# A change to a kernel

A Trainium2 kernel in raw Bass. Each change is traced through the code before it is run; then its result is given, and at the end why.

## The inputs

From the reference program:

~~~python
kernel_name = 'mk_hybrid_d1_jaxref_r8_52f1ac'
~~~

The reference program's inputs, by name, type and shape:

~~~text
L0_attn_a_x: float32 [1, 2048, 256]
L0_attn_a_Wq: float32 [256, 256]
L0_attn_a_bq: float32 [256]
L0_attn_a_Wk: float32 [64, 256]
L0_attn_a_bk: float32 [64]
L0_attn_a_Wv: float32 [64, 256]
L0_attn_a_bv: float32 [64]
L0_attn_a_Wo: float32 [256, 256]
L0_attn_a_bo: float32 [256]
L0_attn_b_Wq: float32 [256, 256]
L0_attn_b_Wk: float32 [256, 256]
L0_attn_b_Wv: float32 [256, 256]
L0_attn_b_Wo: float32 [256, 256]
L0_ffn_gate_W_packed: int32 [2048, 128]
L0_ffn_gate_scales: float32 [2048, 8]
L0_ffn_up_W_packed: int32 [2048, 128]
L0_ffn_up_scales: float32 [2048, 8]
L0_ffn_down_W_packed: int32 [256, 1024]
L0_ffn_down_scales: float32 [256, 64]
~~~

## The kernel

This version passes the check below. Parts that the changes do not touch are left out, as marked.

~~~python
from contextlib import ExitStack
import numpy as np
import concourse.bass as bass
from concourse import mybir
F32 = mybir.dt.float32
F32R = mybir.dt.float32r
I32 = mybir.dt.int32
BF16 = mybir.dt.bfloat16
ALU = mybir.AluOpType
ACT = mybir.ActivationFunctionType
AX = mybir.AxisListType
P = 128
S = 2048
D = 256
NB = S // P
KC = D // P
TW = 512
NT = S // TW
BT = TW // P
HD = 16
NHEAD = 16
GH = 4
NG = NHEAD // GH
QROWS = 3 * HD
HALF = 64
MAXROW = HALF - 1
MASKED = -1.0e30
F = 2048
NF = F // P
BLK = 32
EPS = 1e-5
SCALE = HD ** -0.5
VC = 32
WCH = 6 * P
class Tools:
# ... lines 36 to 45 left out
    def sem(self, name):
        return Tools.whole.enter_context(self.nc.semaphore(f"{name}_{self.at}"))
ONE = 1
def start_from_one(eng, sems):
    for sem in sems:
        eng.sem_inc(sem, ONE)
def hold(eng, per, sem, value):
    eng.wait_ge(sem, ONE + value)
# ... lines 54 to 73 left out
class Dequant:
    def __init__(self, t, carve, io, per):
        self.io, self.per = io, per
# ... lines 77 to 82 left out
        self.s_ld = [t.sem(f"s_dq_ld{i}") for i in range(2)]
        self.s_st = [t.sem(f"s_dq_st{i}") for i in range(2)]
        self.s_x, self.s_c, self.s_wv, self.s_hl = (t.sem(n) for n in ("s_dq_x", "s_dq_c", "s_dq_wv", "s_dq_hl"))
    def load(self, sp, j):
        n, b, io = j, j % 2, self.io
        if j >= 2:
            sp.wait_ge(self.s_x, j - 1)
        for m, w in enumerate(("gate", "up")):
            sp.dma_start(self.pk[b][:, m * P:(m + 1) * P],
                         io[w].rearrange("(n p) k -> n p k", p=P)[bass.ds(n, 1), :, :].rearrange("o p k -> p (o k)")).then_inc(self.s_ld[b], 16)
        sp.dma_start(self.pk[b][:, 2 * P:3 * P].rearrange("p (h k) -> p h k", h=2),
                     io["down"].rearrange("(h p) k -> p h k", p=P)[:, :, bass.ds(n * 64, 64)]).then_inc(self.s_ld[b], 16)
    def unpack(self, dve, j):
        b = j % 2
        dve.wait_ge(self.s_ld[b], 48 * (j // 2 + 1))
# ... lines 98 to 102 left out
    def transpose(self, pe, j, part, out):
        pe.wait_ge(self.s_wv, j + 1)
        for c in range(3):
            at = (3 * part + c) * P
            last = pe.transpose(out[:, c * P:(c + 1) * P], self.wv[:, at:at + P], self.per["ident"][:, :])
        return last
    def fetch(self, act, j, part, src):
        act.wait_ge(self.s_hl, j)
        return act.activation(self.wt[:, part * WCH // 2:(part + 1) * WCH // 2], src[:, 0:WCH // 2], ACT.Copy)
    def values(self, pool, s_f, count):
        flat = lambda x: x[:, :, :].rearrange("p n k -> p (n k)")
        r1, r2, mf, sf = self.r1[:, :], self.r2[:, :], self.mf[:, :], self.sf[:, :]
        CH = 8
        for j in range(NF):
            n, b = j, j % 2
            done = [0]
            def step(op):
                op.then_inc(self.s_c, 1)
# ... lines 121 to 126 stand in the diff
            done[0] += 1
            pool.tensor_scalar(r2, flat(self.mg), 6.0, 2.0, ALU.max, ALU.mult).then_inc(self.s_c, 1)
            done[0] += 1
            step(pool.tensor_scalar(sf, flat(self.sg), -1.0, 0.5, ALU.mult, ALU.add))
            step(pool.tensor_tensor(r1, r1, r2, ALU.add))
            step(pool.tensor_tensor(mf, mf, r1, ALU.add))
            step(pool.tensor_tensor(mf, mf, sf, ALU.mult))
            sc = self.per["scales"][:, bass.ds(n, 1), :].rearrange("p o s -> p (o s)")
            pool.tensor_tensor(self.wv[:, :].rearrange("p (s n) -> p s n", n=BLK),
                               self.mf[:, :].rearrange("p (s n) -> p s n", n=BLK),
                               sc.unsqueeze(2).to_broadcast([P, 24, BLK]), ALU.mult).then_inc(self.s_wv, 1)
            pool.wait_ge(s_f, count(j))
            if j >= 2:
                pool.wait_ge(self.s_st[b], 16 * (j // 2))
            pool.tensor_copy(self.st[b][:, 0, :], self.wt[:, :]).then_inc(self.s_c, 1)
            pool.wait_ge(self.s_c, (n + 1) * CH)
# ... lines 143 to 145 left out
            pool.dma_start(self.per["w_scr"][bass.ds(n, 1), :, :].rearrange("o p n -> p (o n)"),
                           self.st[b][:, :, :].bitcast(F32).rearrange("p a n -> p (a n)")).then_inc(self.s_st[b], 16)
        for b in range(2):
            pool.wait_ge(self.s_st[b], 16 * NF // 2)
class NormT:
    def __init__(self, nc, t, per, slots):
        self.nc, self.per, self.slots = nc, per, slots
        self.xnt = t.sb("xnt", [P, 2, KC, S], F32R)
        self.xn = t.sb("xn", [P, BT, D])
# ... lines 155 to 157 left out
        self.s_c, self.s_xn, self.s_t, self.s_h, self.s_l = (t.sem(n) for n in ("ln_c", "ln_xn", "ln_t", "ln_h", "ln_l"))
# ... lines 159 to 171 left out
    def scales(self, dve, tile):
# ... lines 173 to 176 left out
        c = slice(tile * BT, (tile + 1) * BT)
# ... lines 178 to 192 left out
    def turn(self, pe, blk):
        pe.wait_ge(self.s_xn, blk + 1)
        n = len(self.slots)
        if blk >= n:
            pe.wait_ge(self.s_l, blk - n + 1)
        for k in range(KC):
            op = pe.transpose(self.slots[blk % n][:, k, :], self.xn[:, blk % BT, k * P:(k + 1) * P], self.per["ident"][:, :])
        op.then_inc(self.s_t, 1)
    def part(self, hl, blk):
        return self.xnt[:, hl, :, blk * P:(blk + 1) * P]
    def high(self, act, blk):
        act.wait_ge(self.s_t, blk + 1)
        act.activation(self.part(0, blk), self.slots[blk % len(self.slots)][:, :, :], ACT.Copy).then_inc(self.s_h, 1)
    def low(self, dve, blk):
        dve.wait_ge(self.s_h, blk + 1)
        dve.tensor_tensor(self.part(1, blk), self.slots[blk % len(self.slots)][:, :, :], self.part(0, blk).bitcast(F32),
                          ALU.subtract).then_inc(self.s_l, 1)
    def wait_tile(self, eng, tile):
        eng.wait_ge(self.s_l, (tile + 1) * BT)
# ... lines 212 to 218 stand in the diff
def relayout(t, shared):
    return [[("RL", t, f, 0)] for f in range(3)] if shared else [[("RL", t, f, a) for a in range(2)] for f in range(2)]
def attention_plan(extra):
    order = [(g, t) for g in range(NG) for t in (range(NT) if g % 2 == 0 else range(NT - 1, -1, -1))]
    pairs = [("M", g, t, qb, p, c) for g, t in order for qb in range(BT) for p in range(2) for c in range(t + 1)]
    first, ends, total = [], [], 0
    for g, t in order:
        first.append(total)
        total += BT * GH * (t + 1)
        ends.append(total)
    def ahead(s):
        tail = len(order) - NT
        if s < first[1]:
            return min(ends[1], LEAD + (ends[1] - LEAD) * s // (first[1] - 6))
        for k in range(1, len(order) - 1):
            if first[k] <= s < first[k + 1] and (k < NT - 1 or k >= tail):
# ... lines 235 to 237 left out
    plan, made, rows, turns = [], 0, [], []
    def after(x):
        if x[3:6] == (BT - 1, 1, x[2]):
            rows.append([("R", x[1], x[2]), 2 if x[1:3] == (0, 0) else 4])
    def pass_rows():
        for r in list(rows):
            r[1] -= 1
            if r[1] < 0:
                plan.append(r[0])
                rows.remove(r)
    def both_halves():
        x = pairs[made // 2]
        plan.extend([x + (0,), x + (1,)])
        after(x)
        pass_rows()
        return made + 2
# ... lines 254 to 289 stand in the diff
            for h in range(GH):
                if done and h % 2 == 0:
                    at = done[2] - BT * done[1]
                    if at < 2 or h == (0 if at == BT - 1 else 2):
                        plan.append(("PV",) + done + (1 if at >= 2 else h // 2,))
                    if h:
                        pass_turns()
                    if h == 0 and at == BT - 1:
                        turns.append([("O",) + done[:2], 3])
                while rows and rows[0][0][1:] == (g, t):
                    pass_rows()
                due += later.get(s, [])
                if made % 2 == 0:
                    plan += due + [o for o, n in turns if n < 0]
                    due, turns = [], [o for o in turns if o[1] >= 0]
                plan.append(("S", g, t, kb, h))
                if made < ahead(s) or made % 2:
                    x = pairs[made // 2]
                    plan.append(x + (1 - h % 2,))
                    made += 1
                    if made % 2 == 0:
# ... lines 311 to 313 left out
                while made % 2 == 0 and made + 1 < ahead(s) - 1:
                    made = both_halves()
            if extra and chunk >= 0 and place == 6:
                plan.extend([("T", chunk, 0), ("T", chunk, 1)])
            late.append((g, t, kb))
            step += 1
    for done in late:
        for half in range(2):
            if half or done[2] - BT * done[1] < 2:
                plan.append(("PV",) + done + (half,))
    return order, plan + [o for o, _ in turns] + [("O",) + order[-1]]
class Heads:
    def __init__(self, t_, carves, per, layer):
        self.per, self.layer = per, layer
        self.shared = layer == "a"
        self.NKP = 1 if self.shared else 2
        self.VW = VC if self.shared else GH * VC
        self.qt = [c.take((2, S), F32R) for c in carves]
        self.kt = [c.take((self.NKP, S), F32R) for c in carves]
# ... lines 333 to 355 stand in the diff
        self.st = t.sb("ln_stats", [P, NB, 6])
        self.mv = t.sb("ln_meanvar", [P, NB, 2])
        self.sm = t.sb("ln_small", [P, 3, NB])
        self.s_c, self.s_xn = t.sem("ln_c"), t.sem("ln_xn")
        self.links = 0
    def chained(self, dve, op):
        self.links += 1
        op.then_inc(self.s_c, 1)
        dve.wait_ge(self.s_c, self.links)
    def stats(self, dve, tile):
        x, st, mv = self.per["x"], self.st, self.mv
        blocks = range(tile * BT, (tile + 1) * BT)
        for b in blocks:
            op = dve.bn_stats(st[:, b, :], x[:, b, :])
        self.chained(dve, op)
        for b in blocks:
            op = dve.bn_aggr(mv[:, b, :], st[:, b, :])
        self.chained(dve, op)
    def scales(self, dve, tile, end):
        c = slice(tile * BT, end * BT)
# ... lines 376 to 386 left out
def attention_block(nc, io, per, layer):
    rope = layer == "a"
    extra = rope
    with ExitStack() as ctx:
        t_ = Tools(nc, ctx)
        NPR = 4
        NSB = 3
        NV = NG if rope else NHEAD
        VN = NV * HD
# ... lines 396 to 400 left out
        heads = Heads(t_, [Carve(*unit), late], per, layer)
        shared, NKP = heads.shared, heads.NKP
        dq = Dequant(t_, late, io, per) if extra else None
# ... lines 404 to 406 left out
        nat = Carve(praw, None).take((3, D))
        nat_late = t_.sb("nat_late", [P, 4, D]) if rope else None
        xnt = [early.take((2, KC, TW), F32R) for _ in range(2)]
        xn = early.take((BT, D))
# ... lines 411 to 415 left out
        if rope:
            cos, sin = early.take((S,)), early.take((S,))
            bias, sign, bv = early.take((3, 2)), early.take((1,)), early.take((64,))
            wrot = early.take((2, KC, D + 64), F32R)
            ra, rb = ([early.take((TW,)) for _ in range(2)] for _ in range(2))
        mp = [t_.sb(f"chunk_max{i}", [P, BT, GH, NT]) for i in range(2)]
# ... lines 422 to 428 left out
        ps_s = [t_.ps(f"ps_s{i}", [P, TW]) for i in range(NSB)]
        ps_o = t_.ps("ps_o", [P, TW])
        qt, kt, vg = ([x[g % 2] for g in range(NG)] for x in (heads.qt, heads.kt, heads.vg))
        q_scr, k_scr, v_scr = per["q_scr"], per["k_scr"], per["v_scr_" + layer]
        x, wt = per["x"], per["wt_" + layer]
        s_ld = t_.sem("s_group_in")
        s_sel, s_pad = t_.sem("s_select"), t_.sem("s_key_pad")
        s_rf, s_rd, s_neg, s_s, s_e, s_pv, s_ot, s_rc = (t_.sem(n) for n in (
            "s_ring_full", "s_ring_done", "s_neg", "s_scores", "s_exp", "s_pv", "s_ot", "s_recip"))
        s_row = [t_.sem(f"s_max_row{u}") for u in range(2)]
        s_h, s_hi, s_vz, s_v0 = (t_.sem(n) for n in ("s_high", "s_part_hi", "s_v_zero", "s_v_first"))
        s_out = [t_.sem(f"s_part_out{i}") for i in range(NST)]
        s_vd = [t_.sem(f"s_v_out{i}") for i in range(2)]
        if rope:
            s_m, s_id, s_wrot, s_add, s_lo = (t_.sem(n) for n in ("s_memset", "s_ident", "s_w_rot", "s_rope_sum", "s_part_lo"))
            s_wl = [t_.sem(f"s_w_in{i}") for i in range(2)]
            s_x = [t_.sem(f"s_x_in{i}") for i in range(NT)]
            s_bias, s_rope, s_later = t_.sem("s_bias_in"), t_.sem("s_rope_in"), t_.sem("s_scales_in")
            s_bs, s_ra = t_.sem("s_bias_sign"), t_.sem("s_rope_a")
        NF_T, N_OUT = 3 if rope else 2, 16 * 2
        order, plan = attention_plan(extra)
        rank = {x: k for k, x in enumerate(order)}
# ... lines 451 to 456 left out
        ends = places([y for y in plan if second(y)])
        ringed = places(list(dict.fromkeys(y[:6] for y in plan if y[0] in ("M", "O", "W", "TU", "PJ", "VJ"))))
        scored, rows = places([y for y in plan if y[0] in scored_kinds]), places([y for y in plan if y[0] == "R"])
        pvs = places([y[:4] for y in plan if y[0] == "PV" and y[4] == 1])
        turned = places([y for y in plan if y[0] in ("W", "TU")])
        last_v = ringed[("VJ", NT - 1)] + 1
        def part_no(y):
            return y[1] * NF_T + y[2]
        half = [slice(HALF * h, HALF * (h + 1)) for h in range(2)]
        plain = [slice(HALF * h, HALF * h + MAXROW) for h in range(2)]
        shifted = half
        ident, above, below = per["half_ident"], per["above"], per["below"]
# ... lines 469 to 474 left out
        def weights_turned(g, slot):
            n = w_groups[g][1]
            return slot[:, :, :].rearrange("p a n -> p (a n)")[:, 0:n * D].rearrange("p (c k n) -> p c k n", c=n, k=KC)
# ... lines 478 to 490 left out
        def written(eng, t):
            for b in range(NST):
                eng.wait_ge(s_out[b], N_OUT * count_of(b, t))
            eng.wait_ge(s_vd[t % 2], 16 * (t // 2 + 1))
        def laid_out(t):
            return scored[relayout(t, shared)[-1][-1]] + 1
        def biases(eng):
            bq = io["bq"].rearrange("(g f i j o) -> f j g i o", f=2, i=HD, j=2, o=1)
# ... lines 499 to 509 left out
        def _(sp):
            if rope:
                def pairs(w):
                    return [io[w].rearrange("(g f r) d -> f g r d", f=2, r=2 * HD)[f, :, :, :] for f in range(2)]
# ... lines 514 to 524 left out
                for t in range(2, NT):
# ... lines 526 to 532 left out
            def scratch(t, f):
                cols = slice(t * TW, (t + 1) * TW)
# ... lines 535 to 537 left out
                scr = k_scr if f == NF_T - 1 else q_scr
                for a, part in enumerate((hi, lo)):
                    if rope:
                        skip, count = (HD, 64) if f == 2 else (2 * HD, P)
                        r0 = P * (f % 2)
                        dst, src = scr[a, r0 + skip:r0 + count, cols], part[b][skip:count, :]
                    else:
                        dst = scr[a, :, cols].rearrange("(h r) s -> r h s", h=2)[2 * HD:P, :, :]
                        src = part[b][2 * HD:P, :].rearrange("p (h s) -> p h s", h=2)
                    sp.dma_start(dst, src.bitcast(F32)).then_inc(s_out[b], 16)
            for y in plan:
                if y[0] == "PJ":
                    scratch(y[1], y[2])
                elif y[0] == "VJ":
                    t = y[1]
                    sp.wait_ge(s_rd, ringed[y] + 1)
                    sp.dma_start(v_scr[t * BT:(t + 1) * BT, :, heads.VW:].rearrange("b p n -> p b n"),
                                 vst[t % 2][:, :, heads.VW // VC:, :].rearrange("p b h d -> p b (h d)")).then_inc(s_vd[t % 2], 16)
                elif y[0] == "WL":
                    g = y[1]
                    if g > 1:
                        sp.wait_ge(s_rf, ringed[("W", g - 1)] + 1)
# ... lines 560 to 571 stand in the diff
                    sp.wait_ge(s_e, scored[y] + 1)
# ... lines 573 to 586 stand in the diff
        def _(pe):
            def slot(y):
                n = ringed[y[:6]]
                if n >= 2:
                    pe.wait_ge(s_rd, n - 1)
                return ring[n % 2]
            def bank(y):
                n = scored[y]
                if n >= NSB:
                    pe.wait_ge(s_e, n - NSB + 1)
                return ps_s[n % NSB]
            def parts(t, k, cols=slice(0, TW)):
                return xnt[t % 2][:, 0, k, cols], xnt[t % 2][:, 1, k, cols]
            def columns(w, k, at, n):
                return w[:, 0, k, at:at + n], w[:, 1, k, at:at + n]
            def warm(n):
                for _ in range(n):
                    pe.matmul(ps_s[NSB - 1][:, 0:2 * P], ident[:, 0, :], ident[:, :, :].rearrange("p a n -> p (a n)"),
                              start=True, stop=True)
            for y in plan:
                if y[0] == "F":
                    warm(y[1])
                elif y[0] == "W":
                    g = y[1]
                    if g == 0:
                        pe.wait_ge(s_id, 13)
                        warm(40)
                    pe.wait_ge(s_wl[min(g, 1)], w_landed[g])
                    out = slot(y)
                    dst = weights_turned(g, out)
                    first, n, _ = w_groups[g]
                    for c in range(n):
                        for k in range(KC):
                            op = pe.transpose(dst[:, c, k, :], (nat_late if g else nat)[:, c, k * P:(k + 1) * P], per["ident"][:, :])
                    op.then_inc(s_rf, 1)
                elif y[0] == "TU":
                    t = y[1]
                    out = tile_turned(slot(y))
                    for b in range(BT):
                        pe.wait_ge(ln.s_xn, t * BT + b + 1)
                        for k in range(KC):
                            op = pe.transpose(out[:, b, k, :], xn[:, b, k * P:(k + 1) * P], per["ident"][:, :])
                    op.then_inc(s_rf, 1)
                elif y[0] == "PJ":
                    _, t, f = y
                    if f == 0:
                        pe.wait_ge(s_rd, ringed[("TU", t)] + 1)
                    out = slot(y)
                    for a in range(2):
                        at, count = feats(f) if rope else ((2 * f + a) * P, P)
# ... lines 637 to 639 left out
                        for k in range(KC):
                            op = split3(pe, out[0:count, a, :], columns(w, k, at, count), parts(t, k), k == 0, k == KC - 1)
                    op.then_inc(s_rf, 1)
                elif y[0] == "VJ":
# ... lines 644 to 646 left out
                    for b in range(BT):
                        for k in range(KC):
                            op = split3(pe, v_block(out, b), parts(t, k, slice(b * P, (b + 1) * P)),
                                        columns(wt, k, at, VN), k == 0, k == KC - 1)
                    op.then_inc(s_rf, 1)
                elif y[0] == "RL":
# ... lines 653 to 659 left out
                    cols = slice(a * TW, (a + 1) * TW)
                    key = f == NF_T - 1
                    pe.matmul(out[:, :], sel[0:2 * HD, 3 if key else 0, :], lo[b][0:2 * HD, cols], start=True, stop=False)
                    pe.matmul(out[:, :], sel[0:2 * HD, 2 if key else 1, :], hi[b][0:2 * HD, cols],
                              start=False, stop=True).then_inc(s_s, 1)
                elif y[0] == "M":
                    _, g, t, qb, p, c, h = y
                    if (qb, p, c) == (0, 0, 0):
                        if g:
                            pe.wait_ge(s_ld, heads.n_load * g)
# ... lines 670 to 675 left out
                    op = pe.matmul(out[:, h, 0:w], qt[g][plain[h], p, q0:q0 + P],
                                   kt[g][plain[h], p % NKP, c * TW:c * TW + w], start=True, stop=c < t)
                    if c == t:
                        for a in range(2):
                            op = pe.matmul(out[:, h, w - P:w], ident[half[h], a, :], above[half[h], a, :],
# ... lines 681 to 683 left out
                elif y[0] == "R":
# ... lines 685 to 687 left out
                    for b in range(BT):
                        last = pe.transpose(out[0:GH, b * P:(b + 1) * P], neg[rank[g, t] % 2][:, b, :], per["ident"][:, :])
                    last.then_inc(s_s, 1)
                elif y[0] == "T":
                    dq.transpose(pe, y[1], y[2], bank(y)).then_inc(s_s, 1)
                elif y[0] == "S":
# ... lines 694 to 700 left out
                    op = pe.matmul(out[:, 0:TW - w0], kt[g][shifted[h % 2], (h // 2) % NKP, kb * P:(kb + 1) * P],
                                   qt[g][shifted[h % 2], h // 2, t * TW + w0:(t + 1) * TW],
                                   start=True, stop=not diagonal)
                    if diagonal:
                        for a in range(2):
                            op = pe.matmul(out[:, 0:P], ident[half[h % 2], a, :], below[half[h % 2], a, :],
                                           start=False, stop=a == 1)
                    op.then_inc(s_s, 1)
                elif y[0] == "PV":
# ... lines 710 to 713 left out
                    c = slice(max(width(t, kb), TW // 2 * part), TW // 2 * (part + 1))
                    n = pvs[y[:4]]
                    for h in range(GH):
                        v = vg[g][:, kb, 0:VC] if shared else vg[g][:, kb, h * VC:(h + 1) * VC]
                        last = pe.matmul(ps_o[32 * h:32 * h + VC, c], v, pr[n % NPR][:, h, c],
                                         start=kb == 0 and part == 0, stop=kb == BT * (t + 1) - 1)
                    if part:
                        last.then_inc(s_pv, 1)
                elif y[0] == "O":
# ... lines 723 to 725 left out
                    for b in range(BT):
                        last = pe.transpose(out[:, 0, b * P:(b + 1) * P], ot[:, b * P:(b + 1) * P], per["ident"][:, :])
                    last.then_inc(s_rf, 1)
        @block.scalar
        def _(act):
# ... lines 731 to 734 left out
            def rotated():
                act.wait_ge(s_rd, ringed[("W", 0)] + 1)
                for hl in range(2):
                    for k in range(KC):
                        for n, src, dst in ((D, 0, 0), (64, D, D)):
                            w = wt[:, hl, k, src:src + n].bitcast(F32).rearrange("p (i j) -> p i j", j=2)
                            r = wrot[:, hl, k, dst:dst + n].rearrange("p (i j) -> p i j", j=2)
# ... lines 742 to 744 left out
            for y in plan:
                if y[0] == "W":
                    act.wait_ge(s_rf, ringed[y] + 1)
                    act.activation(weights(y[1], 0), weights_turned(y[1], ring[ringed[y] % 2]), ACT.Copy).then_inc(s_h, 1)
                elif y[0] == "TU":
# ... lines 750 to 753 left out
                elif y[0] == "PJ":
# ... lines 755 to 758 left out
                    if rope:
                        count = feats(y[2])[1]
                        act.wait_ge(s_add, n + 1)
                        act.activation(hi[b][0:count, :], ra[n % 2][0:count, :], ACT.Copy).then_inc(s_hi, 1)
# ... lines 763 to 765 left out
                if y[0] in scored_kinds:
                    act.wait_ge(s_s, scored[y] + 1)
                    src = ps_s[scored[y] % NSB]
                if y[0] == "R":
# ... lines 770 to 772 left out
                    act.activation(row[k % 2][:, :], src[0:GH, :], ACT.Copy).then_inc(s_e, 1)
                elif y[0] == "T":
                    dq.fetch(act, y[1], y[2], src).then_inc(s_e, 1)
                elif y[0] == "RL":
                    _, t, f, a = y
                    cols = slice(t * TW, (t + 1) * TW)
                    if f < NF_T - 1:
                        dst = heads.qt[0][:, f if rope else a, cols]
                        act.activation(dst, src[:, :], ACT.Copy).then_inc(s_e, 1)
                    else:
                        if (t, a) == (0, 0):
                            act.wait_ge(s_pad, 1)
                        act.activation(heads.kt[0][:, a, cols], src[:, :], ACT.Identity, bias=pad[:, 0:1]).then_inc(s_e, 1)
                elif y[0] == "S":
                    _, g, t, kb, h = y
                    n = pvs[("PV", g, t, kb)]
                    w0 = width(t, kb)
                    if h == 0 and n >= NPR:
                        act.wait_ge(s_pv, n - NPR + 1)
                    act.activation(pr[n % NPR][:, h, w0:TW], src[:, 0:TW - w0], ACT.Exp, scale=SCALE).then_inc(s_e, 1)
                elif y[0] == "PV" and y[4] == 1 and y[3] == BT * (y[2] + 1) - 1:
                    act.wait_ge(s_pv, pvs[y[:4]] + 1)
                    k = rank[y[1:3]]
                    if k:
                        before = ("O",) + order[k - 1]
                        act.wait_ge(s_rf, ringed[before] + 1)
                    act.activation(ot[:, :], ps_o[:, :], ACT.Copy).then_inc(s_ot, 1)
        @block.gpsimd
        def _(pool):
            def masks():
                whole = per["ident"]
# ... lines 804 to 809 left out
                pool.memset(ident[:, :, :], 0.0).then_inc(s_m, 1)
                for dst, far in ((above, (0, 1)), (below, (1, 0))):
                    for a in range(2):
                        for h in range(2):
                            pool.memset(dst[:, a, h * HALF:(h + 1) * HALF], MASKED if (a, h) == far else 0.0).then_inc(s_m, 1)
                pool.wait_ge(s_m, 12)
                for a in range(2):
                    cols = slice(a * HALF, (a + 1) * HALF)
                    for h in range(2):
                        r = slice(h * HALF, (h + 1) * HALF)
                        pool.wait_ge(s_id, 1 + 3 * (2 * a + h))
                        pool.affine_select(out=ident[r, a, cols], in_=ident[r, a, cols],
                                           compare_op=ALU.not_equal, fill=1.0,
                                           base=0, pattern=[[-1, HALF]], channel_multiplier=1).then_inc(s_id, 1)
                        pool.affine_select(out=above[r, a, cols], in_=above[r, a, cols],
                                           compare_op=ALU.is_ge, fill=MASKED,
                                           base=0, pattern=[[-1, HALF]], channel_multiplier=1).then_inc(s_id, 1)
                        pool.affine_select(out=below[r, a, cols], in_=below[r, a, cols],
                                           compare_op=ALU.is_ge, fill=MASKED,
                                           base=0, pattern=[[1, HALF]], channel_multiplier=-1).then_inc(s_id, 1)
                pool.wait_ge(s_id, 13)
            def selections():
                picks = ((0, slice(0, 1), False), (1, slice(1, 3), False), (2, slice(0, 3, 2), True), (3, slice(1, 2), True))
                pool.memset(sel[:, :, :].bitcast(F32), 0.0).then_inc(s_sel, 1)
                pool.wait_ge(s_sel, 1)
                for i, js, key in picks:
                    dst = sel[0:2 * HD, i, :].rearrange("p (h j d) -> p h j d", h=2, d=HD)[:, :, js, :]
                    n = len(range(4)[js])
                    if key and shared:
                        src = per["ident"][0:2 * HD, 0:HD].unsqueeze(1).unsqueeze(1).to_broadcast([2 * HD, 2, n, HD])
                    else:
                        src = per["ident"][0:2 * HD, 0:2 * HD].rearrange("p (h d) -> p h d", h=2).unsqueeze(2).to_broadcast([2 * HD, 2, n, HD])
                    pool.tensor_copy(dst, src).then_inc(s_sel, 1)
                pool.tensor_tensor(pad[:, :], per["ident"][:, MAXROW:MAXROW + 1], per["ident"][:, P - 1:P], ALU.add).then_inc(s_pad, 1)
# ... lines 844 to 846 left out
            for i in range(2):
                pool.memset(vst[i][:, :, :, HD:HD + 1], 1.0).then_inc(s_vz, 1)
                pool.memset(vst[i][:, :, :, HD + 1:VC], 0.0).then_inc(s_vz, 1)
            if rope:
                biases(pool)
            for t in range(NT):
                if rope:
                    for f in range(NF_T):
                        n = part_no(("PJ", t, f))
                        count = feats(f)[1]
                        a, b = ra[n % 2][0:count, :], rb[n % 2][0:count, :]
                        pool.wait_ge(s_rd, ringed[("PJ", t, f)] + 1)
                        pool.tensor_tensor(a, a, b, ALU.add).then_inc(s_add, 1)
                        pool.wait_ge(s_hi, n + 1)
                        pool.tensor_tensor(lo[n % NST][0:count, :], a, hi[n % NST][0:count, :].bitcast(F32),
                                           ALU.subtract).then_inc(s_lo, 1)
                pool.wait_ge(s_rd, ringed[("VJ", t)] + 1)
                pool.tensor_copy(heads.vg[0][:, t * BT:(t + 1) * BT, :].rearrange("p b (h d) -> p b h d", d=VC),
                                 vst[t % 2][:, :, 0:heads.VW // VC, :]).then_inc(s_v0, 1)
            pool.wait_ge(s_rf, last_v)
            pool.wait_ge(s_rd, last_v)
            written(pool, NT - 2)
            written(pool, NT - 1)
            pool.wait_ge(s_e, laid_out(NT - 1))
# ... lines 871 to 876 stand in the diff
            def chunk_max(y, n):
                _, g, t, qb, p, c = y
                w = TW if c < t else (qb + 1) * P
                dve.tensor_reduce(mp[rank[y[1:3]] % 2][:, qb, 2 * p:2 * p + 2, c], ring[n % 2][:, :, 0:w], AX.X, ALU.max).then_inc(s_rd, 1)
            def tile_max(g, t):
                k = rows[("R", g, t)]
                if k >= 2:
                    dve.wait_ge(s_s, scored[("R",) + order[k - 2]] + 1)
                dve.tensor_reduce(neg[k % 2][:, :, :], mp[k % 2][:, :, :, 0:t + 1], AX.X, ALU.max, negate=True).then_inc(s_neg, 1)
            def normalize(g, t, n):
                o = ring[n % 2][:, 0, :].rearrange("p (q h d) -> p q h d", q=BT, h=GH)
                k = rank[g, t]
                dve.reciprocal(rc[k % 2][:, :].rearrange("p (q h) -> p q h", q=BT), o[:, :, :, HD]).then_inc(s_rc, 1)
                dve.wait_ge(s_rc, k + 1)
                dst = per["att"][:, t * BT:(t + 1) * BT, g * GH * HD:(g + 1) * GH * HD]
                dve.tensor_tensor(dst.rearrange("p b (h d) -> p b h d", h=GH), o[:, :, :, 0:HD],
                                  rc[k % 2][:, :].rearrange("p (q h) -> p q h", q=BT).unsqueeze(3).to_broadcast([P, BT, GH, HD]),
                                  ALU.mult).then_inc(s_rd, 1)
            def signed_bias():
                dve.wait_ge(s_bias, 16 * 13)
                for r, c in ((P, slice(0, 2)), (64, slice(2, 3))):
# ... lines 898 to 900 left out
            def rope_parts(y):
                _, t, f = y
                n, count = part_no(y), feats(f)[1]
                cols = slice(t * TW, (t + 1) * TW)
                src = ring[ringed[y] % 2]
# ... lines 906 to 911 left out
                dve.scalar_tensor_tensor(out=ra[n % 2][0:count, :], in0=src[0:count, 0, :], scalar=bias[0:count, f, 0:1],
                                         in1=cos[0:count, cols], op0=ALU.add, op1=ALU.mult).then_inc(s_ra, 1)
                dve.scalar_tensor_tensor(out=rb[n % 2][0:count, :], in0=src[0:count, 1, :], scalar=bias[0:count, f, 1:2],
                                         in1=sin[0:count, cols], op0=ALU.add, op1=ALU.mult).then_inc(s_rd, 1)
            for y in plan:
                n = ringed.get(y[:6])
                if y[0] == "LS":
# ... lines 919 to 921 left out
                elif y[0] == "LC":
                    ln.scales(dve, *y[1:])
                elif y[0] == "N":
                    if y[1]:
                        dve.wait_ge(s_rf, ringed[("TU", y[1] - 1)] + 1)
                    for b in range(BT):
                        ln.norm(dve, xn[:, b, :], y[1] * BT + b)
                elif y[0] == "W":
# ... lines 930 to 932 left out
                elif y[0] == "TU":
# ... lines 934 to 936 left out
                elif y[0] == "PJ" and rope:
                    rope_parts(y)
                elif y[0] == "PJ":
# ... lines 940 to 943 left out
                elif y[0] == "VJ":
# ... lines 945 to 951 left out
                    src = ring[n % 2][:, :, :].rearrange("p a n -> p (a n)")[:, 0:BT * VN].rearrange("p (b h d) -> p b h d", b=BT, d=HD)
                    dst = vst[t % 2][:, :, :, 0:HD]
                    if rope:
                        dve.tensor_tensor(dst, src, bv.rearrange("p (h d) -> p h d", d=HD).unsqueeze(1).to_broadcast([P, BT, NV, HD]),
                                          ALU.add).then_inc(s_rd, 1)
                    else:
                        dve.tensor_copy(dst, src).then_inc(s_rd, 1)
                elif y[0] == "X":
                    dq.unpack(dve, y[1])
                elif y[0] == "M" and y in ends:
# ... lines 962 to 966 left out
                elif y[0] == "O":
                    dve.wait_ge(s_rf, n + 1)
                    normalize(y[1], y[2], n)
def output_phase(nc, io, per, layer):
    wo = 3 * P if layer == "a" else 6 * P
    with ExitStack() as ctx:
        t = Tools(nc, ctx)
        ps = [t.ps(f"at_ps{i}", [P, KC, P]) for i in range(2)]
        po = [t.ps(f"o_ps{i}", [P, D]) for i in range(2)]
        at = [t.sb(f"att_t{i}", [P, 2, KC, P], F32R) for i in range(2)]
        s_t, s_h, s_l, s_o, s_x, s_b = (t.sem(n) for n in ("s_t", "s_h", "s_l", "s_o", "s_x", "s_b"))
        att, x, wt = per["att"], per["x"], per["wt_" + layer]
        block = ctx.enter_context(nc.Block())
        @block.tensor
        def _(pe):
            def turn(b):
                if b >= 2:
                    pe.wait_ge(s_l, b - 1)
                for k in range(KC):
                    last = pe.transpose(ps[b % 2][:, k, :], att[:, b, k * P:(k + 1) * P], per["ident"][:, :])
                last.then_inc(s_t, 1)
            turn(0)
            for b in range(NB):
# ... lines 990 to 994 left out
                for k in range(KC):
                    a = at[b % 2]
                    last = split3(pe, po[b % 2][:, :], (a[:, 0, k, :], a[:, 1, k, :]),
                                  (wt[:, 0, k, wo:wo + D], wt[:, 1, k, wo:wo + D]), k == 0, k == KC - 1)
# ... lines 999 to 1006 left out
        def add(dve, b):
            dve.wait_ge(s_o, b + 1)
            if layer == "a":
# ... lines 1010 to 1021 left out
        def _(pool):
            for b in range(NB if layer == "a" else 0):
                pool.tensor_tensor(x[:, b, :], x[:, b, :], per["bo"][:, :], ALU.add).then_inc(s_b, 1)
def mlp_phase(nc, io, per, store):
    LAG = 2
    with ExitStack() as ctx:
        t = Tools(nc, ctx)
        w = t.sb("w_mlp", [P, NF, 2, WCH], F32R)
        ps_g = [t.ps(f"ps_g{i}", [P, TW]) for i in range(2)]
        ps_u = [t.ps(f"ps_u{i}", [P, TW]) for i in range(2)]
        ps_d = t.ps("ps_d", [P, BT, D])
# ... lines 1033 to 1040 left out
        s_gu, s_sq, s_arg, s_th, s_gl, s_i, s_ih, s_il, s_d, s_dx, s_out = (t.sem(n) for n in (
# ... lines 1042 to 1046 left out
        def _(sp):
            for n in range(NF):
                sp.dma_start(w[:, n, :, :].bitcast(F32).rearrange("p a n -> p (a n)"), per["w_scr"][n, :, :]).then_inc(s_w[n], 16)
            if store:
                ov = io["out"].rearrange("o (b p) d -> p (o b) d", p=P)
                with sp.Fori(0, NT) as i:
                    hold(sp, per, s_dx, i + 1)
                    sp.dma_start(ov[:, bass.ds(i * BT, BT), :], per["x"][:, bass.ds(i * BT, BT), :]).then_inc(s_out, 16)
                sp.wait_ge(s_out, 16 * NT)
        @block.tensor
        def _(pe):
# ... lines 1058 to 1061 left out
            def down(i, n):
                pe.wait_ge(s_il, ONE + i * NF + (n + 1))
                if n == 0:
                    pe.wait_ge(s_dx, ONE + i)
                for b in range(BT):
                    c = slice(b * P, (b + 1) * P)
                    last = split3(pe, ps_d[:, b, :], (ih[n % NI][:, c], il[n % NI][:, c]),
                                  (w[:, n, 0, 4 * P:6 * P], w[:, n, 1, 4 * P:6 * P]), n == 0 and b % 2 == 0,
                                  n == NF - 1 and b % 2 == 1)
                last.then_inc(s_d, 1)
            def tile(i):
                beside = isinstance(i, int)
                cols = slice(0, TW) if beside else bass.ds(i * TW, TW)
                for n in range(NF):
                    if beside and 3 <= n < 3 + NB - BT:
                        ln.turn(pe, BT + n - 3)
                    if beside:
                        pe.wait_ge(s_w[n], 32 if store else 16)
                    if not beside or n >= 2:
                        pe.wait_ge(s_i, ONE + i * NF + (n - 1))
# ... lines 1082 to 1089 left out
                    elif not beside:
                        down(i - 1, NF + n - LAG)
            tile(0)
            ln.wait_tile(pe, NT - 1)
            with pe.Fori(1, NT) as i:
                tile(i)
            for n in range(NF - LAG, NF):
                down(NT - 1, n)
        @block.scalar
        def _(act):
# ... lines 1100 to 1102 left out
            def tile(i):
                beside = isinstance(i, int)
                def first(n):
                    act.wait_ge(s_gu, ONE + i * NF + (n + 1))
                    if not beside or n >= 2:
                        act.wait_ge(s_th, ONE + i * NF + (n - 1))
                    act.activation(ta[n % 2][:, :], ps_g[n % 2][:, :], ACT.Square, scale=B ** 0.5).then_inc(s_sq, 1)
                def third(i, n):
                    act.wait_ge(s_i, ONE + i * NF + (n + 1))
                    if not beside or n >= NI:
                        act.wait_ge(s_d, ONE + i * NF + (n - NI + 1))
                    act.activation(ih[n % NI][:, :], ti[n % 2][:, :], ACT.Copy).then_inc(s_ih, 1)
                for n in range(NF):
                    first(n)
                    act.wait_ge(s_arg, ONE + i * NF + (n + 1))
                    if not beside or n >= 2:
                        act.wait_ge(s_gl, ONE + i * NF + (n - 1))
# ... lines 1120 to 1122 left out
                    if beside and 3 <= n < 3 + NB - BT:
                        ln.high(act, BT + n - 3)
                third(i, NF - 1)
            tile(0)
            with act.Fori(1, NT) as i:
                tile(i)
        @block.vector
        def _(dve):
# ... lines 1131 to 1136 left out
            def add(i):
                dve.wait_ge(s_d, ONE + i * NF + NF)
                x = per["x"][:, bass.ds(i * BT, BT), :]
                dve.tensor_tensor(x, x, ps_d[:, :, :], ALU.add).then_inc(s_dx, 1)
            def tile(i):
                beside = isinstance(i, int)
                for n in range(NF):
                    b = n % 2
                    if beside and n % BT < 3 and n // BT + 1 < NT:
                        (ln.stats, ln.scales, ln.norm)[n % BT](dve, n // BT + 1)
                    dve.wait_ge(s_sq, ONE + i * NF + (n + 1))
                    dve.scalar_tensor_tensor(out=ta[b][:, :], in0=ta[b][:, :], scalar=1.0, in1=ps_g[b][:, :],
                                             op0=ALU.add, op1=ALU.mult).then_inc(s_arg, 1)
                    if not beside and n == LAG:
                        add(i - 1)
                    dve.wait_ge(s_th, ONE + i * NF + (n + 1))
                    dve.scalar_tensor_tensor(out=tb[b][:, :], in0=tb[b][:, :], scalar=1.0, in1=ps_g[b][:, :],
                                             op0=ALU.add, op1=ALU.mult).then_inc(s_gl, 1)
                    dve.wait_ge(s_gl, ONE + i * NF + (n + 1))
                    if not beside or n >= 2:
                        dve.wait_ge(s_il, ONE + i * NF + (n - 1))
                    dve.scalar_tensor_tensor(out=ti[b][:, :], in0=ps_u[b][:, :], scalar=0.5, in1=tb[b][:, :],
                                             op0=ALU.mult, op1=ALU.mult).then_inc(s_i, 1)
                    if beside and 3 <= n < 3 + NB - BT:
                        ln.low(dve, BT + n - 3)
            tile(0)
            with dve.Fori(1, NT) as i:
                tile(i)
            add(NT - 1)
        @block.gpsimd
        def _(pool):
            start_from_one(pool, [s_il])
            with pool.Fori(0, NT) as i:
                for n in range(NF):
                    pool.wait_ge(s_ih, ONE + i * NF + (n + 1))
                    pool.tensor_tensor(il[n % NI][:, :], ti[n % 2][:, :], ih[n % NI][:, :].bitcast(F32),
                                       ALU.subtract).then_inc(s_il, 1)
def attend(nc, io, per, layer):
    with ExitStack() as ctx:
        per["att"] = Tools(nc, ctx).sb("attended", [P, NB, D])
        attention_block(nc, io, per, layer)
        output_phase(nc, io, per, layer)
def build(nc, io):
    Tools.phases = 0
    with ExitStack() as ctx:
        Tools.whole = ctx
        t = Tools(nc, ctx)
        per = {
            "x": t.sb("x", [P, NB, D]),
            "wt_b": t.sb("w_t_b", [P, 2, KC, 8 * P], F32R),
            "ident": t.sb("ident", [P, P]),
# ... lines 1188 to 1190 left out
            "q_scr": nc.dram_tensor("q_scr", (2, NHEAD * HD, S), F32, kind="Internal").ap(),
            "k_scr": nc.dram_tensor("k_scr", (2, NHEAD * HD, S), F32, kind="Internal").ap(),
            "v_scr_a": nc.dram_tensor("v_scr_a", (NB, P, NG * VC), F32, kind="Internal").ap(),
            "v_scr_b": nc.dram_tensor("v_scr_b", (NB, P, NHEAD * VC), F32, kind="Internal").ap(),
            "w_scr": nc.dram_tensor("w_scr", (NF, P, 2 * WCH), F32, kind="Internal").ap(),
            "held": t.sem("s_held"), "s_w": [t.sem(f"s_w{n}") for n in range(NF)],
        }
        with ExitStack() as first:
            e = Tools(nc, first)
            per.update(wt_a=e.sb("w_t_a", [P, 2, KC, 5 * P], F32R), bo=e.sb("bo", [P, D]),
                       scales=e.sb("scales", [P, NF, 24]), consts=e.sb("consts", [P, 2]))
# ... lines 1202 to 1212 left out
def shape_constants():
    inv = (np.float32(1.0) / np.float32(10000.0) ** (np.arange(0, HD, 2, dtype=np.float32) / np.float32(HD))).astype(np.float32)
    ang = np.arange(S, dtype=np.float32)[None, :] * inv[(np.arange(P) % HD) // 2][:, None]
    sign = np.where(np.arange(P) % 2 == 0, -1.0, 1.0).astype(np.float32)[:, None]
    return {"cos": np.cos(ang).astype(np.float32), "sin": np.sin(ang).astype(np.float32), "sign": sign}
def kernel(**inputs):
# ... lines 1219 to 1222 left out
    for key, a in [(k, inputs[n]) for k, n in _NAMES.items()] + list(shape_constants().items()):
        a = np.ascontiguousarray(a)
        arrays[f"in_{key}"] = a
        io[key] = nc.dram_tensor(f"in_{key}", a.shape, mybir.dt.from_np(a.dtype), kind="ExternalInput").ap()
    io["out"] = nc.dram_tensor("out", (1, S, D), F32, kind="ExternalOutput").ap()
# ... lines 1228 to 1230 left out
~~~

## The check

Each version is built for the chip and then run in the instruction-level simulator with its race detector on. The run must end, and the outputs must be finite and agree with the reference within bounds. A version can fail by a data race, a semaphore race, a deadlock, NaN or inf, wrong values, a read of memory that it has not written, or a refusal by the build. The simulator fills memory that was never written with NaN and refuses most reads of bytes that still belong to an earlier tile.

## Change 1, to the kernel above

~~~diff
--- before.py
+++ after.py
@@ -121,6 +121,8 @@
                 done[0] += 1
                 pool.wait_ge(self.s_c, n * CH + done[0])
             pool.wait_ge(self.s_x, n + 1)
+            if n + 2 < NF:
+                self.load(pool, n + 2)
             pool.tensor_copy(mf, flat(self.mg)).then_inc(self.s_c, 1)
             done[0] += 1
             pool.tensor_scalar(r1, flat(self.mg), 4.0, -16.0, ALU.max, ALU.add).then_inc(self.s_c, 1)
@@ -212,7 +214,8 @@
     def parts(self, k, cols):
         return self.xnt[:, 0, k, cols], self.xnt[:, 1, k, cols]
 SLACK = 14
-LEAD = 32
+LEAD = 24
+LOADS = 13
 LATE = 2
 def projection(t, shared):
     return [("PJ", t, f) for f in range(3 if shared else 2)] + [("VJ", t)]
@@ -254,36 +257,37 @@
     def pass_turns():
         for o in turns:
             o[1] -= 1
-    def opening(t, count):
+    def opening(t, count, beside=(), after_turn=()):
+        nonlocal made
         laid = relayout(t - 1, extra) if t else []
         items = projection(t, extra)
         for k, y in enumerate(items):
             plan.extend(laid[k] if k < len(laid) else [])
             plan.append(y)
+            if k == 0:
+                plan.extend(beside)
+            if k == len(items) - 3 and t + 1 < NT:
+                plan.extend([("TU", t + 1), *after_turn])
             for _ in range(count * (k + 1) // len(items) - count * k // len(items)):
-                both_halves_now()
-    def both_halves_now():
-        nonlocal made
-        made = both_halves()
-    plan += [("LS", 0), ("LC", 0, 1), ("N", 0)] + ([("W", 0)] if extra else [("F", 40)]) + [("TU", 0), ("F", 12)]
-    plan += [("LS", 1), ("LC", 1, 2), ("N", 1)]
-    opening(0, 0)
-    plan += [("TU", 1), ("LS", 2), ("LS", 3), ("LC", 2, 4), ("N", 2)]
-    opening(1, 0)
-    plan += [("TU", 2), ("N", 3)]
-    opening(2, LEAD // 4)
-    plan += [("TU", 3)]
-    opening(3, LEAD // 4)
+                made = both_halves()
+    plan += [("LS", 0), ("LC", 0, 1), ("N", 0), ("LS", 1)] + ([("W", 0)] if extra else [("F", 40)])
+    plan += [("TU", 0), ("F", 12), ("LC", 1, 2), ("N", 1)]
+    opening(0, 0, [("LS", 2)], [("LS", 3), ("LC", 2, 4), ("N", 2)])
+    opening(1, 0, [], [("N", 3)])
+    opening(2, LEAD // 6)
+    opening(3, LEAD // 3)
+    plan.append(("F", 8))
     later = {2 + 4 * k: laid for k, laid in enumerate(relayout(NT - 1, extra))}
     turned = {30: ("WL", 1), 36: ("W", 1), 42: ("WL", 2), 50: ("W", 2), 56: ("WL", 3), 64: ("W", 3)} if extra else {}
     late, due, s, step = [], [], 0, 0
     for g, t in order:
         for kb in range(BT * (t + 1)):
             chunk, place = divmod(step - 16, 9)
-            if extra and step == 12:
-                plan.append(("D",))
             if extra and chunk >= 0 and place == 0:
                 plan.append(("X", chunk))
+            k = step % (BT * NT * (NT + 1) // 2) - 3
+            if g + 1 < NG and 0 <= k < LOADS:
+                plan.append(("LD", g + 1, k))
             if step in turned:
                 due.append(turned[step])
             done = late.pop(0) if len(late) == LATE else None
@@ -333,23 +337,23 @@
         self.vg = [c.take((NB, self.VW)) for c in carves]
         self.s_clr = t_.sem("s_clear")
         self.n_clear = 2
-        self.n_load = 16 * 13
+        self.n_load = 16 * LOADS
     def clear(self, pool, u):
         pool.memset(self.kt[u][:, :, :].bitcast(F32), 1.0).then_inc(self.s_clr, 1)
         pool.memset(self.qt[u][:, :, :].bitcast(F32), 0.0).then_inc(self.s_clr, 1)
-    def load(self, sp, g, sem):
-        u = g % 2
-        HI, LO = 0, 1
-        for h in range(2):
-            for j in range(3):
-                to = slice(HALF * h + j * HD, HALF * h + (j + 1) * HD)
-                q = self.per["q_scr"][(LO, HI, HI)[j], :, :].rearrange("(p e r) s -> e r p s", p=2, r=HD)
-                sp.dma_start(self.qt[u][to, :, :].bitcast(F32), q[2 * g + h, :, :, :]).then_inc(sem, 16)
-                k = self.per["k_scr"][(HI, LO, HI)[j], :, :].rearrange("(p e r) s -> e r p s", p=2, r=HD)
-                k = k[g, :, 0:1, :] if self.shared else k[2 * g + h, :, :, :]
-                sp.dma_start(self.kt[u][to, :, :].bitcast(F32), k).then_inc(sem, 16)
-        v = self.per["v_scr_" + self.layer].rearrange("b p n -> p b n")
-        sp.dma_start(self.vg[u][:, :, :], v[:, :, bass.ds(g * self.VW, self.VW)]).then_inc(sem, 16)
+    def load(self, sp, g, k, sem):
+        u, HI, LO = g % 2, 0, 1
+        if k < LOADS - 1:
+            h, j, key = k // 6, k // 2 % 3, k % 2 == 1
+            to = slice(HALF * h + j * HD, HALF * h + (j + 1) * HD)
+            scr = self.per["k_scr" if key else "q_scr"][((HI, LO, HI) if key else (LO, HI, HI))[j], :, :]
+            scr = scr.rearrange("(p e r) s -> e r p s", p=2, r=HD)
+            src = scr[g, :, 0:1, :] if key and self.shared else scr[2 * g + h, :, :, :]
+            dst = (self.kt if key else self.qt)[u][to, :, :].bitcast(F32)
+        else:
+            dst = self.vg[u][:, :, :]
+            src = self.per["v_scr_" + self.layer].rearrange("b p n -> p b n")[:, :, bass.ds(g * self.VW, self.VW)]
+        sp.dma_start(dst, src).then_inc(sem, 16)
 class TileNorm:
     def __init__(self, t, per):
         self.per = per
@@ -560,12 +564,16 @@
                     at, n, _ = w_groups[g]
                     for c in range(n):
                         sp.dma_start(nat_late[:, c, :], whole[at + c]).then_inc(s_wl[1], 16)
-                elif y[0] == "D":
-                    sp.wait_ge(heads.s_clr, heads.n_clear)
-                    for j in range(2):
-                        dq.load(sp, j)
-                elif y[0] == "X" and 1 <= y[1] < NF - 1:
-                    dq.load(sp, y[1] + 1)
+                elif y[0] == "LD":
+                    _, g, k = y
+                    if k == 0 and g == 1:
+                        sp.wait_ge(heads.s_clr, heads.n_clear)
+                        for t in range(NT):
+                            written(sp, t)
+                    elif k == 0:
+                        gone = order[(g - 1) * NT - 1]
+                        sp.wait_ge(s_pv, pvs[("PV",) + gone + (BT * (gone[1] + 1) - 1,)] + 1)
+                    heads.load(sp, g, k, s_ld)
                 elif y[0] == "R":
                     _, g, t = y
                     k = rows[y]
@@ -573,14 +581,6 @@
                     for p in range(2):
                         sp.dma_start(qt[g][MAXROW:MAXROW + HALF + 1:HALF, p, t * TW:(t + 1) * TW].bitcast(F32),
                                      row[k % 2][2 * p:2 * p + 2, :].bitcast(F32)).then_inc(s_row[k % 2], 16)
-                    if (g, t) == (0, 2):
-                        sp.wait_ge(heads.s_clr, heads.n_clear)
-                        for t in range(NT):
-                            written(sp, t)
-                        heads.load(sp, 1, s_ld)
-                    elif (g, t) in ((1, 2), (2, 1)):
-                        sp.wait_ge(s_pv, pvs[("PV",) + order[g * NT - 1] + (BT * (order[g * NT - 1][1] + 1) - 1,)] + 1)
-                        heads.load(sp, g + 1, s_ld)
             if rope:
                 sp.wait_ge(s_later, 16 * 5)
         @block.tensor
@@ -871,6 +871,8 @@
             pool.wait_ge(s_v0, NT)
             heads.clear(pool, 1)
             if extra:
+                for j in range(2):
+                    dq.load(pool, j)
                 dq.values(pool, s_e, lambda j: scored[("T", j, 1)] + 1)
         @block.vector
         def _(dve):
~~~

### Trace

1. Hunks in order.
   - `values`: Pool calls `self.load(pool, n + 2)` after its `s_x` wait. It touches `pk[b]` and `s_dq_ld{b}`.
   - `LEAD` goes from 32 to 24, and `LOADS = 13` is new.
   - `opening` gains `beside` and `after_turn`. `TU t+1` now sits inside the projections of tile t, and LS/LC/N move. `("F", 8)` follows `opening(3, LEAD // 3)`. "D" goes and "LD" comes.
   - `Heads.load` issues one DMA per call. `n_load` is 16*13, as before.
   - SP: the "D" and "X" loads go. "LD" replaces the loads under "R".
   - Pool: `dq.load(pool, 0)` and `dq.load(pool, 1)` after `heads.clear`.

2. Could Pool overwrite `pk[b]` while VectorE unpacks it? `load` with j = n+2 waits for `s_x >= n+1`, and Pool has just waited for the same value. For j=2 that is 1, for j=9 it is 8, for j=15 it is 14. The lines inside `unpack` that raise `s_x` are left out, but the load threshold is the old one. Each `s_ld[b]` gets 48 per load, and the next load on that b starts only after the previous one was consumed, so `48 * (j // 2 + 1)` cannot be met by mixed increments. The increments all come from Pool DMAs. Closed.

3. Is the late region free for the first two loads? Pool has waited for `s_rf` and `s_rd` at `last_v`, `written` for the last two tiles, `s_e` at `laid_out(NT - 1)`, and `s_v0` at NT. The last of these shows that Pool's own copies out of `vst` completed. The clear memsets go to `kt[1]` and `qt[1]`, which are separate carvings. Closed.

4. Can the loads deadlock? Steps number 4*(4+8+12+16) = 160. X chunk c falls at step 16+9c, and the last T at 157. Load n+2 is issued in Pool's trip n, which needs T(n-1) and X(n), both before X(n+2) in the plan. Loads 0 and 1 need RL(3), due at s = 2, 6, 10, long before step 16. No cycle.

5. LD for g+1 takes steps 3 to 15 of each group's 40, k = 0..12: per half three q and three k copies, then v, so 13 DMAs, total 208 as `n_load` says. The k//6, k//2%3 and k%2 decoding gives the same pairs as the old loops. For g=1, k=0 waits for the clear and all `written(t)`. For g=2, `gone` is `order[3]`, the last tile of group 0; its last PV comes out two steps into group 1, before LD at step 3. R rows behind LD on SP wait only for work preceding them. Group g+1's M work starts near the end of the previous group's lead, after step 15 as far as the printed part of `ahead` shows. Closed.

6. Does the earlier TU overwrite `xnt`? TU(t+1) fills `xnt[(t+1)%2]`, last read by VJ(t-1). ScalarE acts on TU output, and PE's transposes come after VJ(t-1)'s matmuls; the Trainium skill's TensorE page says matmuls complete in program order. `xn`: N(2) waits for the `s_rf` of TU(1), placed just before it; N(3) follows TU(2), and N(1) follows TU(0). LC(1,2) follows LS 1, and LC(2,4) follows LS 2 and LS 3. Closed.

7. M counts: opening 2 gives 24//6 = 4 pairs and opening 3 gives 8, so 24 halves equal `LEAD`. Tile 0 has 8 pairs, so the fourth pair of opening 3 ends it, and R(0,0) comes out after the sixth (counter 2, then 1, 0, -1). RL(0) and RL(1) precede the M work that needs them.

8. `("F", 8)` runs `warm(8)`: `pe.matmul(ps_s[NSB - 1][:, 0:2 * P], ...)`, with no wait in it. NSB is 3, so this writes bank 2 of the scores ring. The other F items come before any scored item. Is bank 2 free at the new place?
   Layer a: RL(0) takes scored 0..2, RL(1) 3..5. Opening 3 then gives RL(2,0)=6, PJ(3,0), 2 pairs, RL(2,1)=7, PJ(3,1), 2 pairs, RL(2,2)=8, PJ(3,2), 2 pairs, R(0,0)=9, VJ(3), 2 pairs, F. Item 8 lives in 8%3 = bank 2. ScalarE reads it with `act.activation(heads.kt[0][:, a, cols], src[:, :], ACT.Identity, ...)`.

9. Does something make PE know that read is done? It needs `s_e >= 9`. `bank` for R, n=9, waits for `n - NSB + 1` = 7. M of tile 1 needs RL(1), `s_e` 6. The last pair is two ring items after VJ(3), so `slot` waits for the `s_rd` of VJ(3). That comes from VectorE. In layer a, `rope_parts` for PJ(3,2) raises `s_rd` without needing ScalarE's result for it; reusing `ra[n % 2]` needs Pool's work on PJ(3,0), which is before RL(2,2) on ScalarE. VectorE's M reductions and the first `tile_max` (k<2) wait for no `s_e`. VJ reuse of `vst[1]` needs Pool's trip for tile 1. None reaches ScalarE's item 8. The waits at the head of VJ, on PE and VectorE, are left out, but nothing printed gives them a reason to name `s_e` 9.

10. Layer b: RL(2) is 8..11, and item 11 is in bank 2. The PJ lines are left out; if VectorE's low part there needs ScalarE's high part of PJ(3,1), which follows item 11, that would order it. This does not help layer a.

11. ScalarE can lag: it runs RL(2,2), then waits for `s_add` of PJ(3,2), and so on, while PE goes on to F. The PSUM page says TensorE writing a bank × quadrant that ScalarE reads is a collision, and nothing arbitrates. Even where the timing happens to be kind, no semaphore chain orders the warm write after the read.

12. Weighing: Pool loads, LD and the moved TU all close. The open place is the new `F` in bank 2 against ScalarE's read of scored item 8 in layer a, certain by the printed waits though some are unseen. The race detector is forecast to report it before any wrong value is compared.

Verdict before the run: it fails with a data race (chance of passing: 17 in 100).

### Result

The version failed with a data race.

~~~text
PsumBankConflict: PSUM bank conflict (core 0): PE WRITE(ps_s2_4) and the earlier Activation READ(ps_s2_4) both use PSUM bank 6, partitions 0-31, and nothing orders them: the earlier instruction is Activation instruction #42 and engine PE is only synchronized with Activation instructions through #39.
Prior Instruction I-5906 : ACT Activation wait:S[s_scores_4]>=9 out=[dt.float32r@unit_rounded_4_set+5120:[[6144, 128], [1, 512]]] in=[dt.float32@ps_s2_4_set:[[512, 128], [1, 512]], dt.float32@key_pad_4_set:[[1, 128], [1, 1]], 1, 0] func=ActivationFunctionType.Identity  update:S[s_exp_4]++1
Current Instruction I-727 :  PE Matmult out=[dt.float32@ps_s2_4_set:[[512, 128], [1, 256]]] in=[dt.bfloat16@half_ident_1_set:[[256, 128], [1, 256]], dt.bfloat16@half_ident_1_set:[[256, 128], [1, 128]]] start_tensor_calc=True stop_tensor_calc=True tile_size=(128, 128) tile_position=(0, 0) 
~~~

## Trying a fix

Steps 8 and 9 found this fault. The message's ACT read with `wait:S[s_scores_4]>=9` is their scored item 8, `RL(2,2)`; the PE write is `warm(8)` into `ps_s2_4`. ACT's #42 is that read, and PE was synchronized only through #39. The wait belongs at `F`, covering layer b's item 11 too.

~~~diff
--- before.py
+++ after.py
@@ -606,4 +606,7 @@
             for y in plan:
                 if y[0] == "F":
+                    used = [scored[z] + 1 for z in plan[:plan.index(y)] if z in scored and scored[z] % NSB == NSB - 1]
+                    if used:
+                        pe.wait_ge(s_e, used[-1])
                     warm(y[1])
                 elif y[0] == "W":
~~~

PE now waits for `s_e` 9 in layer a and 12 in layer b before `warm(8)`, so ScalarE's last read of that bank is finished. The earlier `F` items find an empty list. ScalarE's awaited read needs only work placed before `F`, so no cycle appears. The next user of the bank follows on PE in queue order. The remaining risk is a second fault in the moved turns or loads, whose waits are partly left out. Chance of passing: 83 in 100.

The patched version passed the check.

The run confirms that the added wait closes the reported conflict and that no deadlock or second fault shows in the simulator; the patched version was not run on a chip. The patch cures the fault and keeps `("F", 8)`. It gives up the overlap of this warm-up with ScalarE's reads up to the awaited item. The other warm-ups, `warm(40)` and the `("F", 12)` item, precede every scored item. Whether layer b needed its wait was not tested alone.

## Why change 1 failed

A matmul may write a ring slot only if waits order the slot's last reader before it; this rests on the code's `s_e` waits in `bank`, which `warm` bypasses. Before the change, each `F` item preceded every scored item, so `ps_s[NSB - 1]` was idle there.

A chip could be harmed: the PSUM page says TensorE writing a bank and quadrant while ScalarE reads it raises `PSUM_COLLISION`, and readers mostly get wrong data. Whether the two overlap in time on a chip was not run; a warm write that lands before the read would also replace values that ScalarE has yet to read.

The trace in hindsight. The forecast before the run was right, and steps 8 and 9 decided it. Step 9 rested on left-out lines at the head of VJ; the message settles that doubt. Step 2 rested on left-out `unpack` lines and step 5 on left-out lines of `ahead`; the patched version keeps those changes and passed, which settles them for the simulator only. Step 10's doubt about layer b stays open: the left-out PJ lines decide whether layer b was already ordered, the message reports one pair, in layer a, and the patched version adds the wait in both layers.

To carry over. When a dummy or warm-up matmul is added at a new place in a schedule, find the PSUM bank it writes and check that the last access to that bank by another engine is ordered before it, by a wait there or by an earlier chain of waits; a bank idle at the start may be a live ring slot later.
